# Decoder layer: softcapped self-attention, quantised cross-attention, block-routed feed-forward

A Trainium2 kernel in raw Bass, and a series of changes to it. Each change is traced through the code, then its result is given.

`make_plan` merges three operation streams (self-attention, cross-attention, routed feed-forward) of four batches into one list, and the compute engines walk that list in the same order. The tensor engine fills seven PSUM banks in rotation and raises `filled` once per bank. The scalar and vector engines empty the banks and raise counters, nearly all of them in `sig`, which `claim` waits for before a bank is reused. The sync queue loads weights and per-batch inputs in a fixed order, with waits before it reuses a buffer, and the scalar queue loads the next batch's `xT_s`. Scratch such as `q_tmp` is shared by `context`, `quantise`, `dequantise` and the second layer norm, all on the vector engine, so semaphore waits also order that engine against itself.

## The inputs

The reference program's inputs, by name, type and shape:

~~~text
x: float32 [4, 256, 256]
ctx_2048: float32 [4, 256, 256]
mask_BxSxS2_ff0: float32 [4, 256, 256]
L0_attn_Wqkv: float32 [256, 2560]
L0_attn_Wo: float32 [2048, 256]
L0_xattn_wq: float32 [256, 256]
L0_xattn_bq: float32 [256]
L0_xattn_wk: float32 [256, 256]
L0_xattn_bk: float32 [256]
L0_xattn_wv: float32 [256, 256]
L0_xattn_bv: float32 [256]
L0_xattn_wo: float32 [256, 256]
L0_xattn_bo: float32 [256]
L0_ffn_Wr: float32 [16, 256]
L0_ffn_br: float32 [16]
L0_ffn_W1: float32 [1024, 256]
L0_ffn_W2: float32 [256, 1024]
~~~

## The kernel

This version passes the check below. Parts that the changes do not touch are left out, as marked.

~~~python
from contextlib import ExitStack
import numpy as np
import concourse.bass as bass
from concourse import mybir
F32 = mybir.dt.float32
F32R = mybir.dt.float32r
BF16 = mybir.dt.bfloat16
ACT = mybir.ActivationFunctionType
ALU = mybir.AluOpType
AX_X = mybir.AxisListType.X
P = 128
B, T, C = 4, 256, 256
TT = T // P
CK = C // P
NH, NKV, HD = 16, 2, 128
PAIRS = NH // 2
QUADS = NH // 4
SCALE = 0.08838834764831845
SOFTCAP = 30.0
XH, XD = 16, C // 16
XPAIRS = XH // 2
XW = 2 * XD
NBLK, BLK, TOPK = 16, 64, 4
HID = NBLK * BLK
HT = HID // P
EPS_LN, EPS_Q, QMAX = 1e-5, 1e-8, 127.0
ROUND = 12582912.0
NBANK = 7
NEAR = 3
CONSTS = 12
PIECES = 5
PW = (NH + 2 * NKV) * HD // PIECES
def attention_ops(b):
    ops = [("split_x", b, 0), ("rot", b, 0), ("val", b, 0)]
    for s in range(PAIRS + 6):
        if s < PAIRS:
            ops.append(("rot", b, s + 1))
        j = s - 2
        if 0 <= j < PAIRS:
            ops.append(("near", b, j))
            if j % 2:
                ops.append(("far", b, j // 2))
        j = s - 4
        if 0 <= j < PAIRS:
            ops += [("mix", b, 2 * j), ("mix", b, 2 * j + 1)]
        if 0 <= j - 1 < PAIRS:
            ops.append(("turn", b, j - 1))
        if 0 <= j - 2 < PAIRS:
            ops.append(("proj", b, j - 2))
    return ops + [("norm1", b, 0)]
def cross_ops(b):
    ops = [("ctx", b, 0), ("ctx", b, 1), *(("turn_k", b, i) for i in range(QUADS)),
           ("quant_x", b, 0), ("turn_x", b, 0), ("query", b, 0), ("turn_q", b, 0)]
    for hp in range(XPAIRS + 1):
        if hp < XPAIRS:
            ops.append(("xscore", b, hp))
        if hp % 2 == 0 and hp + 2 < XPAIRS:
            ops.append(("turn_q", b, hp // 2 + 1))
        if hp >= 1:
            ops += [("turn_p", b, 2 * hp - 2), ("turn_p", b, 2 * hp - 1)]
            if hp % 2 == 0:
                ops.append(("xmix", b, hp // 2 - 1))
    return ops + [("turn_o", b, 0), ("turn_o", b, 1), ("quant_o", b, 0), ("turn_ox", b, 0), ("outproj", b, 0)]
def network_ops(b):
    return [(kind, b, 0) for kind in ("turn_z", "route", "turn_r", "turn_m", "hidden", "ffn")]
LENGTH = {"rot": 1.3, "val": 1.3, "near": 0.9, "far": 0.9, "mix": 0.65, "proj": 1.75, "ctx": 1.75,
          "xmix": 1.0, "route": 1.0, "hidden": 7.5, "ffn": 6.9, "split_x": 0.0, "norm1": 0.0, "quant_x": 0.0,
          "quant_o": 0.0, "piece": 0.0}
def sources(op):
    kind, b, i = op
    table = {
        "rot": [("split_x", b, 0, 2.0)],
        "near": [("rot", b, i + 1, 5.0)],
        "far": [("rot", b, 2 * i + 2, 5.0)],
        "mix": [("near", b, i // 2, 3.5), ("far", b, i // 4, 3.5)] if i % 2 else [("near", b, i // 2, 3.5)],
        "turn": [("mix", b, 2 * i + 1, 1.5)],
        "proj": [("turn", b, i, 1.5)],
        "norm1": [("proj", b, PAIRS - 1, 0.5), ("outproj", b - 1, 0, 6.0)],
        "ctx": [("outproj", b - 1, 0, 3.0) if b else ("prep", 0, 1, 5.0)],
        "turn_k": [("ctx", b, 1, 5.0)],
        "quant_x": [("norm1", b, 0, 5.0)],
        "turn_x": [("quant_x", b, 0, 3.5)],
        "query": [("turn_x", b, 0, 1.5)],
        "turn_q": [("query", b, 0, 5.0)],
        "xscore": [("turn_q", b, i // 2, 1.5)],
        "turn_p": [("xscore", b, i // 2, 5.5)],
        "xmix": [("turn_p", b, 4 * i + 3, 1.5)],
        "turn_o": [("xmix", b, QUADS - 1, 1.0)],
        "quant_o": [("turn_o", b, 1, 1.5)],
        "turn_ox": [("quant_o", b, 0, 3.0)],
        "outproj": [("turn_ox", b, 0, 1.5), ("ffn", b - 1, 0, 1.0)],
        "turn_z": [("outproj", b, 0, 6.5)],
        "route": [("turn_z", b, 0, 1.5)],
        "turn_r": [("route", b, 0, 1.0)],
        "turn_m": [("turn_r", b, 0, 6.5)],
        "hidden": [("turn_m", b, 0, 0.5)],
        "ffn": [("hidden", b, 0, 2.0)],
    }
    return [((k, at, n), late) for k, at, n, late in table.get(kind, []) if at >= 0]
def make_plan():
    first = []
    for op in attention_ops(0):
        kind, _, i = op
        if kind == "rot" and i == 0:
            first += [("piece", 0, 0), ("piece", 0, 1)]
        if kind == "rot" and i % 2 and i < PAIRS - 1:
            first.append(("piece", 0, (i + 3) // 2))
        if kind == "turn" and i == PAIRS - 1:
            first += [("prep", 0, 0), ("prep", 0, 1)]
        first.append(op)
    streams = [[op for b in range(B) for op in network_ops(b)],
               [op for b in range(B) for op in cross_ops(b)],
               first + [op for b in range(1, B) for op in attention_ops(b)]]
    end, plan, now = {}, [], 0.0
    heads = streams[2]
    for b in range(B - 1):
        heads.remove(("norm1", b, 0))
        heads.insert(heads.index(("val", b + 1, 0)) + 1, ("norm1", b, 0))
    while any(streams):
        ready = []
        for rank, ops in enumerate(streams):
            if ops and all(source in end for source, _ in sources(ops[0])):
                at = max([end[source] + late for source, late in sources(ops[0])], default=0.0)
                ready.append((max(at, now), rank))
        at, rank = min(ready)
        op = streams[rank].pop(0)
        now = at + LENGTH.get(op[0], 0.45)
        end[op] = now
        plan.append(op)
    return plan
BANKS = {"rot": 1, "val": 1, "near": 1, "far": 1, "mix": 1, "turn": 1, "ctx": 1, "turn_x": 1, "query": 1,
         "turn_k": 1, "turn_q": 1, "xscore": 2, "turn_p": 1, "xmix": 1, "turn_o": 1, "turn_ox": 1,
         "outproj": 1, "turn_z": 1, "route": 1, "turn_r": 1, "turn_m": 1, "hidden": HT, "ffn": 1,
         "prep": 2}
PER = {"x_hi": 1, "x_lo": 1, "roped": 3 * (PAIRS + 1), "rotated": PAIRS + 1, "values": 1,
       "capped": PAIRS + QUADS, "expd": PAIRS + QUADS, "causal": PAIRS + QUADS, "attn_rec": NH,
       "attn": NH, "attn_T": PAIRS, "projected": PAIRS,
       "ln1": 8, "ln2": 11, "ln3": 8, "rstd1": 1, "rstd2": 1, "rstd3": 1,
       "kv": 8, "quant_y": 7, "quant_o": 7, "y_T": 1, "query": 5, "k_T": QUADS, "q_T": QUADS,
       "xmasked": 5 * XPAIRS, "xexp": 4 * XPAIRS, "probs_T_even": XPAIRS, "probs_T_odd": XPAIRS,
       "xout": QUADS, "xattn": 2 * TT, "o_T": 1, "z_T": 1, "logits": 1, "route": 11, "route_exp": 1,
       "mask_T": 1, "gelu": HT // 2, "masked": HT // 2, "stored": 16}
def build_decoder(nc, x, xT, ctxT, mask, wqkv, wo, wkvT, xwq, xwo, xbias, wrT, br, w1T, w2T,
# ... lines 144 to 152 left out
    with ExitStack() as ctx:
        def sb(name, shape, dt=F32, parts=P):
            return ctx.enter_context(nc.sbuf_tensor(name, [parts, *shape], dt))
        def sem(name):
            return ctx.enter_context(nc.semaphore(name))
        banks = [ctx.enter_context(nc.psum_tensor(f"bank{i}", [P, 512], F32)) for i in range(NBANK)]
        acc = ctx.enter_context(nc.psum_tensor("acc", [P, TT, C], F32))
# ... lines 160 to 233 left out
        def count(name, b, i=0):
            return b * PER[name] + i + 1
        def wait_for(eng, name, b, i=0):
            if b >= 0:
                eng.wait_ge(sig[name], count(name, b, i))
        def bank(kind, b, i=0, k=0):
            return banks[where[kind, b, i, k] % NBANK]
        def wait_filled(eng, kind, b, i=0, k=0):
            if b >= 0:
                eng.wait_ge(filled, where[kind, b, i, k] + 1)
        tiles = [(k, i) for k, b_, i in attention_ops(0) if k in ("near", "far")]
        tile_at = {t: n for n, t in enumerate(tiles)}
        def released(key):
            kind, b, i, k = key
            table = {
                "rot": ("roped", 3 * i + 2), "val": ("values", 0),
                "near": ("capped", tile_at.get(("near", i))), "far": ("capped", tile_at.get(("far", i))),
                "mix": ("attn", i), "turn": ("attn_T", i), "ctx": ("kv", 4 * i + 1), "turn_x": ("y_T", 0),
                "query": ("query", 1), "turn_k": ("k_T", i), "turn_q": ("q_T", i),
                "xscore": ("xmasked", 5 * i + 2 * k + 1),
                "turn_p": ("probs_T_odd" if i % 2 else "probs_T_even", i // 2), "xmix": ("xout", i),
                "turn_o": ("xattn", 2 * i + 1), "turn_ox": ("o_T", 0), "outproj": ("ln2", 1),
                "turn_z": ("z_T", 0), "route": ("logits", 0), "turn_r": ("route", 1), "turn_m": ("mask_T", 0),
                "hidden": ("gelu" if k % 2 == 0 else "masked", k // 2), "ffn": ("ln3", 0),
            }
            if kind == "prep":
                return (xw_T_done if k == 0 else xw_scale_done), i + 1
            name, n = table[kind]
            return sig[name], count(name, b, n)
        block = ctx.enter_context(nc.Block())
        @block.sync
        def _(sp):
            rows = lambda a: a.rearrange("(k p) n -> p k n", p=P)
            order = [PIECES - 1, *range(PIECES - 1)]
            def load_tokens(b):
                wait_for(sp, "ln1", b - 1, 7)
                sp.dma_start(x_s[:], rows(x[b])).then_inc(xtok_in, 16)
            def load_context(b):
                wait_filled(sp, "ctx", b - 1, 1)
                sp.dma_start(ctx_s[:], rows(ctxT[b])).then_inc(ctx_in, 16)
            def load_mask(b):
                wait_for(sp, "xmasked", b - 1, 5 * XPAIRS - 2)
                sp.dma_start(mask_s[:], rows(mask[b])).then_inc(mask_in, 16)
            sp.dma_start(xT_s[:], rows(xT[0])).then_inc(x_in, 16)
            sp.dma_start(stage[:, 0], rows(wqkv[:, order[0] * PW:(order[0] + 1) * PW])).then_inc(piece_in[0], 16)
            sp.dma_start(cos_s[:], cos).then_inc(tables_in, 16)
            sp.dma_start(sin_s[:], sin).then_inc(tables_in, 16)
            sp.dma_start(ident_s[:], ident).then_inc(tables_in, 16)
            for n, c in enumerate(order[1:], start=1):
                if n >= 3:
                    sp.wait_ge(piece_lo, n - 2)
                sp.dma_start(stage[:, n % 3], rows(wqkv[:, c * PW:(c + 1) * PW])).then_inc(piece_in[n], 16)
            sp.dma_start(wo_s[:], rows(wo)).then_inc(wo_in, 16)
            load_tokens(0)
            for w, a in enumerate((xwq, xwo)):
                sp.dma_start((z, y1)[w][:], rows(a)).then_inc(xw_in, 16)
            sp.dma_start(bias_s[:].rearrange("p a c -> p (a c)"), xbias.partition_broadcast(P)).then_inc(xbias_in, 16)
            sp.dma_start(wkv_s[:], rows(wkvT)).then_inc(wkv_in, 16)
            load_context(0)
            load_mask(0)
            sp.dma_start(w1_s[:], rows(w1T)).then_inc(ffn_in, 16)
            sp.dma_start(w2_s[:], rows(w2T)).then_inc(ffn_in, 16)
            sp.dma_start(wr_s[:], rows(wrT)).then_inc(route_in, 16)
            sp.dma_start(br_s[:], br).then_inc(route_in, 16)
            for b in range(B):
                if b + 1 < B:
                    load_tokens(b + 1)
                    load_context(b + 1)
                    load_mask(b + 1)
                wait_for(sp, "ln3", b, 7)
                sp.dma_start(rows(out[b]), y3).then_inc(sig["stored"], 16)
            sp.wait_ge(sig["stored"], 16 * B)
        @block.tensor
        def _(pe):
            mm, transpose = nc.tensor.matmul, nc.tensor.transpose
            def claim(kind, b, i=0, k=0):
                n = where[kind, b, i, k]
                if n >= NBANK:
                    pe.wait_ge(*released(used[n - NBANK]))
                return banks[n % NBANK]
            def three_pass(ps, lhs, rhs, k, last):
                for n, (i, j) in enumerate(((0, 0), (0, 1), (1, 0))):
                    ins = mm(ps, lhs[i], rhs[j], start=(k == 0 and n == 0), stop=(last and n == 2))
                return ins
            def rot(b, i):
                ps = claim("rot", b, i)
                wait_for(pe, "x_lo", b)
                pe.wait_ge(piece_lo, 1 if i == 0 else 2 + (i - 1) // 2)
                for m in range(2):
                    c0 = (NH + m if i == 0 else 2 * i - 2 + m) * HD
                    for k in range(CK):
                        w = [a[:, k, c0:c0 + HD] for a in (wq_hi, wq_lo)]
                        ins = three_pass(ps[:, m * T:(m + 1) * T], w, [x_hi[:, k, :], x_lo[:, k, :]], k, k == CK - 1)
                ins.then_inc(filled, 1)
            def val(b):
                ps = claim("val", b)
                wait_for(pe, "x_lo", b)
                c0 = (NH + NKV) * HD
                for t in range(TT):
                    for k in range(CK):
                        xk = [a[:, k, t * P:(t + 1) * P] for a in (x_hi, x_lo)]
                        w = [a[:, k, c0:c0 + NKV * HD] for a in (wq_hi, wq_lo)]
                        ins = three_pass(ps[:, t * C:(t + 1) * C], xk, w, k, k == CK - 1)
                ins.then_inc(filled, 1)
            def near(b, j):
                ps = claim("near", b, j)
                wait_for(pe, "rotated", b, j + 1)
                mm(ps[:, :], k_T[:, j // 4, 0:P], q_T[:, j % 4].rearrange("p h q -> p (h q)"),
                   start=True, stop=True).then_inc(filled, 1)
            def far(b, i):
                ps = claim("far", b, i)
                wait_for(pe, "rotated", b, 2 * i + 2)
                s = (2 * i) % 4
                mm(ps[:].rearrange("p (h q) -> p h q", h=4), k_T[:, i // 2, P:T],
                   q_T[:, s:s + 2, :, P:T].rearrange("p a h q -> p (a h) q"),
                   start=True, stop=True).then_inc(filled, 1)
# ... lines 350 to 364 left out
            def turn(b, j):
                ps = claim("turn", b, j)
                wait_for(pe, "attn", b, 2 * j + 1)
                for m in range(2):
                    for t in range(TT):
                        ins = transpose(ps[:, m * T + t * P:m * T + (t + 1) * P], a_s[:, j % 2, t, m, :], ident_s[:])
                ins.then_inc(filled, 1)
            def proj(b, j):
# ... lines 373 to 382 left out
                ins.then_inc(sig["projected"], 1)
            def prep(i):
                ps = claim("prep", 0, i, 0)[:].bitcast(BF16)
                pe.wait_ge(quant_w, 7 * (i + 1))
# ... lines 387 to 396 left out
            def context(b, t):
                ps = claim("ctx", b, t)
                pe.wait_ge(ctx_in, 16 * (b + 1))
                pe.wait_ge(wkv_in, 16)
                for k in range(CK):
                    ins = mm(ps[:, :], ctx_s[:, k, t * P:(t + 1) * P], wkv_s[:, k, :], start=(k == 0), stop=(k == CK - 1))
                ins.then_inc(filled, 1)
            def turn_ints(kind, b, signal):
                ps = claim(kind, b)[:].bitcast(BF16)
                wait_for(pe, signal, b, 6)
                for k in range(CK):
                    for t in range(TT):
                        ins = transpose(ps[:, k * T + t * P:k * T + (t + 1) * P], q_int[:, t, k * P:(k + 1) * P],
                                        identb_s[:])
                ins.then_inc(filled, 1)
# ... lines 412 to 421 left out
            def stack(kind, b, i):
                ps = claim(kind, b, i)
                if kind == "turn_k":
                    wait_for(pe, "kv", b, 7)
                else:
                    wait_for(pe, "query", b, 4)
# ... lines 428 to 444 left out
            def turn_p(b, h):
                ps = claim("turn_p", b, h)
                hp, m = divmod(h, 2)
                wait_for(pe, "xexp", b, 4 * hp + 2 * m + 1)
                for k in range(TT):
                    for t in range(TT):
                        ins = transpose(ps[:, k * T + t * P:k * T + (t + 1) * P],
                                        xs[:, hp % 2, 2 * m + t, k * P:(k + 1) * P], ident_s[:])
                ins.then_inc(filled, 1)
            def xmix(b, g):
                ps = claim("xmix", b, g)
                wait_for(pe, "probs_T_even", b, 2 * g + 1)
                wait_for(pe, "probs_T_odd", b, 2 * g + 1)
                wait_for(pe, "kv", b, 5)
                for k in range(TT):
                    for m in range(4):
# ... lines 461 to 463 left out
            def turn_o(b, t):
                ps = claim("turn_o", b, t)
                wait_for(pe, "xout", b, QUADS - 1)
                for g in range(QUADS):
                    ins = transpose(ps[:, g * P:(g + 1) * P], xo_T[:, g, t * P:(t + 1) * P], ident_s[:])
                ins.then_inc(filled, 1)
            def turn_z(b):
                ps = claim("turn_z", b)
                wait_for(pe, "ln2", b, 10)
                for k in range(CK):
                    for t in range(TT):
                        ins = transpose(ps[:, k * T + t * P:k * T + (t + 1) * P], z[:, t, k * P:(k + 1) * P], ident_s[:])
                ins.then_inc(filled, 1)
            def route(b):
                ps = claim("route", b)
                wait_for(pe, "z_T", b)
                if b == 0:
                    pe.wait_ge(route_in, 32)
                for k in range(CK):
                    ins = mm(ps[0:NBLK, 0:T], wr_s[:, k, :], z_T[:, k, :], start=(k == 0), stop=(k == CK - 1))
                ins.then_inc(filled, 1)
            def turn_r(b):
                ps = claim("turn_r", b)
                wait_for(pe, "logits", b)
                for t in range(TT):
                    ins = transpose(ps[:, t * NBLK:(t + 1) * NBLK], lg_T[:, t * P:(t + 1) * P],
                                    ident_s[0:NBLK, 0:NBLK])
                ins.then_inc(filled, 1)
            def turn_m(b):
                ps = claim("turn_m", b)[:].bitcast(BF16)
                wait_for(pe, "route", b, 10)
                for t in range(TT):
                    ins = transpose(ps[0:NBLK, t * P:(t + 1) * P], keep[:, t, :], identb_s[:])
                ins.then_inc(filled, 1)
# ... lines 498 to 508 left out
                    wait_for(pe, "mask_T", b)
                    for m in range(2):
                        ins = mm(ps[:, m * T:(m + 1) * T], pick_s[:, 2 * i + m, :], keep_T[:], start=True, stop=True)
                    ins.then_inc(filled, 1)
            def ffn(b):
                ps = claim("ffn", b)
                wait_for(pe, "masked", b, HT // 2 - 1)
                for t in range(TT):
                    for n in range(HT):
                        ins = mm(ps[:, t * C:(t + 1) * C], g_T[:, n, t * P:(t + 1) * P], w2_s[:, n, :],
                                 start=(n == 0), stop=(n == HT - 1))
                ins.then_inc(filled, 1)
            pe.wait_ge(tables_in, 48)
            pe.wait_ge(consts_set, CONSTS)
            for kind, b, i in plan:
                if kind == "rot":
                    rot(b, i)
                elif kind == "val":
                    val(b)
                elif kind == "near":
                    near(b, i)
                elif kind == "far":
                    far(b, i)
                elif kind == "mix":
                    mix(b, i)
                elif kind == "turn":
                    turn(b, i)
                elif kind == "proj":
                    proj(b, i)
                elif kind == "prep":
                    prep(i)
                elif kind == "ctx":
                    context(b, i)
                elif kind == "turn_x":
# ... lines 543 to 572 left out
        def _(act):
            activation, copy = nc.scalar.activation, nc.scalar.copy
            def evacuate(dst, src, kind, b, i, k, name):
                wait_filled(act, kind, b, i, k)
                copy(dst, src).then_inc(sig[name], 1)
            def split_piece(n):
                act.wait_ge(piece_in[n], 16)
                c = PIECES - 1 if n == 0 else n - 1
                copy(wq_hi[:, :, c * PW:(c + 1) * PW], stage[:, n % 3]).then_inc(piece_hi, 1)
            def split_x(b):
                act.wait_ge(x_in, 16 * (b + 1))
                wait_filled(act, "rot", b - 1, PAIRS)
                copy(x_hi[:], xT_s[:]).then_inc(sig["x_hi"], 1)
            def val(b):
                wait_filled(act, "val", b)
                wait_filled(act, "mix", b - 1, NH - 1)
                copy(v_s[:, :, :, 0:HD], bank("val", b)[:].rearrange("p (t g d) -> p t g d", t=TT, g=NKV))\
                    .then_inc(sig["values"], 1)
                if b + 1 < B:
                    wait_for(act, "x_lo", b)
                    act.dma_start(xT_s[:], xT[b + 1].rearrange("(k p) n -> p k n", p=P)).then_inc(x_in, 16)
            def score(kind, b, i):
                n = tile_at[kind, i]
                if kind == "near":
                    dst = p_near[:, i % NEAR].rearrange("p h q -> p (h q)")
                    prev = (b, 2 * (i - NEAR) + 1) if i >= NEAR else (b - 1, 2 * range(i, PAIRS, NEAR)[-1] + 1)
                else:
                    dst = p_far[:, i % 2].rearrange("p h q -> p (h q)")
                    prev = (b, 4 * (i - 2) + 3) if i >= 2 else (b - 1, 4 * (i + QUADS - 2) + 3)
                wait_filled(act, "mix", *prev)
                wait_filled(act, kind, b, i)
                activation(dst, bank(kind, b, i)[:], ACT.Tanh, scale=SCALE / SOFTCAP).then_inc(sig["capped"], 1)
                wait_for(act, "capped", b, n)
                activation(dst, dst, ACT.Exp, scale=SOFTCAP).then_inc(sig["expd"], 1)
            def turn(b, j):
                if j < 2:
                    wait_for(act, "projected", b - 1, PAIRS - 2 + j)
                else:
                    wait_for(act, "projected", b, j - 2)
                evacuate(a_T[:, j % 2].rearrange("p h q -> p (h q)"), bank("turn", b, j)[:], "turn", b, j, 0, "attn_T")
            def prep(i):
                act.wait_ge(filled, where["prep", 0, i, 0] + 1)
                copy(xw_T[:, i].rearrange("p k c -> p (k c)"), bank("prep", 0, i, 0)[:].bitcast(BF16)[:, 0:CK * C])\
                    .then_inc(xw_T_done, 1)
            def stack(kind, b, i, dst, slots, name):
                if i >= slots:
                    wait_filled(act, "xscore", b, 2 * (i - slots) + 1, 1)
                else:
                    wait_filled(act, "xscore", b - 1, 2 * (i - slots + QUADS) + 1, 1)
                evacuate(dst[:, i % slots].rearrange("p a q -> p (a q)"), bank(kind, b, i)[:], kind, b, i, 0, name)
            def xexp(b, hp):
                for n in range(4):
                    wait_for(act, "xmasked", b, 5 * hp + 4)
                    activation(xs[:, hp % 2, n, :], xs[:, hp % 2, n, :], ACT.Exp, bias=xneg[:, hp % 2, n:n + 1])\
                        .then_inc(sig["xexp"], 1)
            def turn_p(b, h):
                if h % 2 == 0:
                    g = h // 4
                    wait_filled(act, "xmix", b if g else b - 1, g - 1 if g else QUADS - 1)
                    evacuate(xp_T[:, (h // 2) % 2, 0].rearrange("p k q -> p (k q)"), bank("turn_p", b, h)[:],
                             "turn_p", b, h, 0, "probs_T_even")
            def route_exp(b):
                wait_for(act, "route", b, 1)
                activation(prob[:], r_in[:], ACT.Exp).then_inc(sig["route_exp"], 1)
            def hidden(b):
                wait_filled(act, "ffn", b - 1)
                for i in range(HT // 2):
                    wait_filled(act, "hidden", b, 0, 2 * i)
                    activation(g_T[:, 2 * i:2 * i + 2, :].rearrange("p t n -> p (t n)"),
                               bank("hidden", b, 0, 2 * i)[:], ACT.Gelu).then_inc(sig["gelu"], 1)
            for kind, b, i in plan:
# ... lines 644 to 669 left out
                elif kind == "xmix":
                    wait_filled(act, "turn_o", b - 1, 1)
                    evacuate(xo_T[:, i, :], bank(kind, b, i)[:, 0:T], kind, b, i, 0, "xout")
                elif kind == "turn_z":
                    wait_filled(act, "hidden", b - 1, 0, HT - 1)
                    evacuate(z_T[:].rearrange("p k q -> p (k q)"), bank(kind, b)[:], kind, b, 0, 0, "z_T")
                elif kind == "route":
                    wait_filled(act, kind, b)
                    activation(lg_T[:], bank(kind, b)[0:NBLK, 0:T], ACT.Identity, bias=br_s[:])\
                        .then_inc(sig["logits"], 1)
# ... lines 680 to 686 left out
        def _(dve):
            v = nc.vector
            def steps(semaphore, base):
                n = [base]
                def do(ins):
                    ins.then_inc(semaphore, 1)
                    n[0] += 1
                def done():
                    dve.wait_ge(semaphore, n[0])
                return do, done
            def split_piece(n):
                dve.wait_ge(piece_hi, n + 1)
                c = PIECES - 1 if n == 0 else n - 1
                cols = slice(c * PW, (c + 1) * PW)
                v.tensor_tensor(wq_lo[:, :, cols], stage[:, n % 3], wq_hi[:, :, cols].bitcast(F32), ALU.subtract)\
                    .then_inc(piece_lo, 1)
            def split_x(b):
                wait_for(dve, "x_hi", b)
                v.tensor_tensor(x_lo[:], xT_s[:], x_hi[:].bitcast(F32), ALU.subtract).then_inc(sig["x_lo"], 1)
            def rope(b, i):
                ps = bank("rot", b, i)[:].rearrange("p (h q) -> p h q", h=2)
# ... lines 708 to 713 left out
                else:
                    j = i - 1
                    wait_filled(dve, "far", *((b, (j - 4) // 2) if j >= 4 else (b - 1, (j + PAIRS - 4) // 2)))
                    dst = q_T[:, j % 4]
                wait_filled(dve, "rot", b, i)
# ... lines 719 to 737 left out
            def layer_norm(n, b, do, done, h, y):
# ... lines 739 to 747 left out
                for t in range(TT):
                    do(v.tensor_scalar(y[:, t, :], h[:, t, :], moments[n][:, t, 0:1], rstd[n][:, t:t + 1],
                                       ALU.subtract, ALU.mult))
            def norm1(b):
                wait_for(dve, "projected", b, PAIRS - 1)
                dve.wait_ge(xtok_in, 16 * (b + 1))
                do, done = steps(sig["ln1"], b * PER["ln1"])
                do(v.tensor_tensor(x_s[:], acc[:], x_s[:], ALU.add))
                wait_for(dve, "ln2", b - 1, 3)
                layer_norm(0, b, do, done, x_s, y1)
            def quantise(src, do, done):
                do(v.tensor_reduce(q_amax[:], src[:], AX_X, ALU.max, apply_absolute_value=True))
                done()
                do(v.tensor_scalar(q_scale[:], q_amax[:], 1.0 / QMAX, EPS_Q, ALU.mult, ALU.max))
                done()
                do(v.reciprocal(q_rs[:], q_scale[:]))
                done()
                for t in range(TT):
                    do(v.tensor_scalar(q_tmp[:, t, :], src[:, t, :], q_rs[:, t:t + 1], QMAX, ALU.mult, ALU.min))
                done()
                do(v.tensor_scalar(q_tmp[:], q_tmp[:], -QMAX, ROUND, ALU.max, ALU.add))
                done()
                do(v.tensor_scalar(q_int[:], q_tmp[:], ROUND, None, ALU.subtract))
            def prep(i):
                src = (z, y1)[i]
                dve.wait_ge(xw_in, 32)
                do, done = steps(quant_w, 7 * i)
                if i:
                    dve.wait_ge(filled, where["prep", 0, 0, 1] + 1)
                quantise(src, do, done)
                done()
                for o in range(CK):
                    v.tensor_scalar(q_tmp[:, o, 0:P], ident_s[:], q_scale[:, o:o + 1], None, ALU.mult)\
                        .then_inc(scale_diag, 1)
                factor = XD ** -0.5 if i == 0 else 1.0
                dve.wait_ge(filled, where["prep", 0, i, 1] + 1)
                v.tensor_scalar(xw_scale[:, i, :], bank("prep", 0, i, 1)[:, 0:C], factor, None, ALU.mult)\
                    .then_inc(xw_scale_done, 1)
                if i == 0:
                    dve.wait_ge(xbias_in, 16)
                    v.tensor_scalar(bias_s[:, 0, :], bias_s[:, 0, :], factor, None, ALU.mult).then_inc(bias_scaled, 1)
            def context(b, t):
                do, done = steps(sig["kv"], b * PER["kv"] + 4 * t)
                wait_filled(dve, "ctx", b, t)
                if t == 0:
                    wait_for(dve, "ln2", b - 1, 10)
                    wait_filled(dve, "xmix", b - 1, QUADS - 1)
                    wait_filled(dve, "turn_q", b - 1, QUADS - 1)
                    if b == 0:
                        dve.wait_ge(xbias_in, 16)
                        dve.wait_ge(filled, where["prep", 0, 1, 1] + 1)
                ps = bank("ctx", b, t)
                do(v.tensor_tensor(q_tmp[:, t, :], ps[:, 0:C], bias_s[:, 1, :], ALU.add))
                do(v.tensor_tensor(xv_s[:, t, :, 0:XD], ps[:, C:2 * C].rearrange("p (h c) -> p h c", h=XH),
                                   bias_s[:, 2, :].rearrange("p (h c) -> p h c", h=XH), ALU.add))
                done()
                k = q_tmp[:, t, :].rearrange("p (h c) -> p h c", h=XH).unsqueeze(2).to_broadcast([P, XH, 2, XD])
                do(v.tensor_copy(parts[:, t, :, 0:4:2, :], k))
                done()
                do(v.tensor_tensor(parts[:, t, :, 1:4:2, :], k, parts[:, t, :, 0:4:2, :].bitcast(F32), ALU.subtract))
            def quant_x(b):
                wait_filled(dve, "turn_ox", b - 1)
                if b == 0:
                    dve.wait_ge(filled, where["prep", 0, 1, 0] + 1)
                do, done = steps(sig["quant_y"], b * PER["quant_y"])
                wait_for(dve, "ln1", b, 7)
                wait_for(dve, "kv", b, 7)
                quantise(y1, do, done)
            def dequantise(ps, w, do):
                for t in range(TT):
                    do(v.scalar_tensor_tensor(q_tmp[:, t, :], ps[:, t * C:(t + 1) * C], q_scale[:, t:t + 1],
                                              xw_scale[:, w, :], ALU.mult, ALU.mult))
            def query(b):
                wait_filled(dve, "query", b)
                if b == 0:
                    dve.wait_ge(xw_scale_done, 2)
                    dve.wait_ge(bias_scaled, 1)
                do, done = steps(sig["query"], b * PER["query"])
                dequantise(bank("query", b), 0, do)
# ... lines 827 to 835 left out
            def xscore(b, hp):
                do, done = steps(sig["xmasked"], b * PER["xmasked"] + 5 * hp)
                if hp >= 2:
                    wait_filled(dve, "turn_p", b, 2 * hp - 3)
                else:
                    wait_filled(dve, "turn_p", b - 1, 2 * (hp + XPAIRS) - 3)
                if hp == 0:
# ... lines 843 to 853 left out
            def turn_p(b, h):
                if h % 2:
                    g = h // 4
                    wait_filled(dve, "xmix", b if g else b - 1, g - 1 if g else QUADS - 1)
                    wait_filled(dve, "turn_p", b, h)
                    v.tensor_copy(xp_T[:, (h // 2) % 2, 1].rearrange("p k q -> p (k q)"), bank("turn_p", b, h)[:])\
                        .then_inc(sig["probs_T_odd"], 1)
            def turn_o(b, t):
                wait_filled(dve, "turn_o", b, t)
                ps = bank("turn_o", b, t)[:].rearrange("p (h w) -> p h w", w=XW)
                rec = xrec[:, t, :].unsqueeze(2)
                v.reciprocal(rec, ps[:, :, XD:XD + 1]).then_inc(sig["xattn"], 1)
                wait_for(dve, "xattn", b, 2 * t)
                v.tensor_tensor(q_tmp[:, t, :].rearrange("p (h c) -> p h c", h=XH), ps[:, :, 0:XD],
                                rec.to_broadcast([P, XH, XD]), ALU.mult).then_inc(sig["xattn"], 1)
            def quant_o(b):
                do, done = steps(sig["quant_o"], b * PER["quant_o"])
                wait_for(dve, "xattn", b, 2 * TT - 1)
                wait_for(dve, "query", b, 4)
                quantise(q_tmp, do, done)
            def outproj(b):
                wait_filled(dve, "outproj", b)
                do, done = steps(sig["ln2"], b * PER["ln2"])
                dequantise(bank("outproj", b), 1, do)
                done()
                do(v.tensor_tensor(q_tmp[:], q_tmp[:], bias_s[:, 3:4, :].to_broadcast([P, TT, C]), ALU.add))
                done()
                do(v.tensor_tensor(q_tmp[:], q_tmp[:], y1[:], ALU.add))
                wait_filled(dve, "turn_z", b - 1)
                wait_for(dve, "ln3", b - 1, 0)
                layer_norm(1, b, do, done, q_tmp, z)
            def router(b):
# ... lines 886 to 893 left out
                do(v.tensor_reduce(r_sum[:], prob[:], AX_X, ALU.add))
                done()
                do(v.reciprocal(r_rec[:], r_sum[:]))
                done()
                do(v.tensor_tensor(prob[:], prob[:], wide(r_rec), ALU.mult))
                done()
                other = prob[:].unsqueeze(2).to_broadcast([P, TT, NBLK, NBLK])
                own = prob[:].unsqueeze(3).to_broadcast([P, TT, NBLK, NBLK])
                do(v.tensor_tensor(above[:], other, own, ALU.is_gt))
                do(v.tensor_tensor(equal[:], other, own, ALU.is_equal))
                done()
                if b == 0:
                    dve.wait_ge(consts_set, CONSTS)
                do(v.tensor_tensor(equal[:], equal[:], before_s[:].unsqueeze(1).to_broadcast([P, TT, NBLK, NBLK]),
                                   ALU.mult))
                done()
                do(v.tensor_tensor(above[:], above[:], equal[:], ALU.add))
                done()
                do(v.tensor_reduce(rank[:], above[:], AX_X, ALU.add))
                done()
                wait_filled(dve, "turn_m", b - 1)
                do(v.tensor_scalar(keep[:], rank[:], TOPK - 0.5, None, ALU.is_lt))
            def hidden(b):
                for i in range(HT // 2):
                    g = g_T[:, 2 * i:2 * i + 2, :].rearrange("p t n -> p (t n)")
                    wait_for(dve, "gelu", b, i)
                    wait_filled(dve, "hidden", b, 0, 2 * i + 1)
                    v.tensor_tensor(g, g, bank("hidden", b, 0, 2 * i + 1)[:], ALU.mult).then_inc(sig["masked"], 1)
            def ffn(b):
                wait_filled(dve, "ffn", b)
                do, done = steps(sig["ln3"], b * PER["ln3"])
                do(v.tensor_tensor(h3.rearrange("p t c -> p (t c)"), bank("ffn", b)[:],
                                   z[:].rearrange("p t c -> p (t c)"), ALU.add))
                if b:
                    dve.wait_ge(sig["stored"], 16 * b)
                layer_norm(2, b, do, done, h3, y3)
            dve.wait_ge(tables_in, 48)
            for kind, b, i in plan:
                if kind == "split_x":
# ... lines 933 to 966 left out
        def _(pool):
            g = nc.gpsimd
            def constants():
                def select(out, pattern, base, channel, op):
                    g.affine_select(out=out, in_=out, compare_op=op, fill=0.0, base=base, pattern=pattern,
                                    channel_multiplier=channel).then_inc(consts_set, 1)
                g.memset(ones[:], 1.0).then_inc(consts_set, 1)
                g.memset(half[:], -0.5).then_inc(consts_set, 1)
                g.memset(v_s[:, :, :, HD:HD + 1], 1.0).then_inc(consts_set, 1)
                g.memset(xv_s[:, :, :, XD:XD + 1], 1.0).then_inc(consts_set, 1)
                g.memset(xv_s[:, :, :, XD + 1:XW], 0.0).then_inc(consts_set, 1)
                g.memset(identb_s[:], 1.0).then_inc(consts_set, 1)
                g.memset(pick_s[:], 1.0).then_inc(consts_set, 1)
                g.memset(before_s[:], 1.0).then_inc(consts_set, 1)
                pool.wait_ge(consts_set, 8)
                select(identb_s[:], [[-1, P]], 0, 1, ALU.is_equal)
                select(before_s[:], [[1, NBLK], [-1, NBLK]], 0, 0, ALU.is_gt)
                select(pick_s[:], [[P, HT], [1, P]], 0, -BLK, ALU.is_ge)
                pool.wait_ge(consts_set, 11)
                select(pick_s[:], [[-P, HT], [-1, P]], BLK - 1, BLK, ALU.is_ge)
            def rotate(b, i):
                n = b * (PAIRS + 1) + i
                dst = k_T[:] if i == 0 else q_T[:, (i - 1) % 4]
                wait_for(pool, "roped", b, 3 * i + 2)
                g.tensor_tensor(dst, dst, rope_t[:, n % 2], ALU.add).then_inc(sig["rotated"], 1)
            def causal(kind, b, i):
                wait_for(pool, "expd", b, tile_at[kind, i])
                p, heads = (p_near[:, i % NEAR, :, 0:P], 2) if kind == "near" else (p_far[:, i % 2], 4)
                g.affine_select(out=p, in_=p, compare_op=ALU.is_ge, fill=0.0, base=0,
                                pattern=[[0, heads], [1, P]], channel_multiplier=-1).then_inc(sig["causal"], 1)
            def inverse_root(n, b, name, step):
                wait_for(pool, name, b, step)
                g.tensor_tensor(rstd[n][:], var_eps[n][:], half[:], ALU.pow).then_inc(sig[f"rstd{n + 1}"], 1)
            constants()
            pool.wait_ge(consts_set, CONSTS)
            for kind, b, i in plan:
                if kind == "rot":
                    rotate(b, i)
                elif kind in ("near", "far"):
                    causal(kind, b, i)
                elif kind == "norm1":
                    inverse_root(0, b, "ln1", 5)
                elif kind == "outproj":
                    inverse_root(1, b, "ln2", 8)
                elif kind == "ffn":
                    inverse_root(2, b, "ln3", 5)
def rope_tables():
    freq = (np.float32(1.0) / np.float32(10000.0) ** (np.arange(0, HD, 2, dtype=np.float32) / np.float32(HD)))
    angle = np.outer(freq.astype(np.float32), np.arange(T, dtype=np.float32)).astype(np.float32)
    cos, sin = np.cos(angle), np.sin(angle)
    return np.concatenate([cos, cos]), np.concatenate([sin, -sin])
def kernel(**inputs):
# ... lines 1019 to 1043 left out
    args = [nc.dram_tensor(k, v.shape, mybir.dt.from_np(v.dtype), kind="ExternalInput").ap() for k, v in arrays.items()]
    out = nc.dram_tensor("out_y", (B, T, C), F32, kind="ExternalOutput").ap()
# ... lines 1046 to 1049 left out
~~~

## The check

Each version is built for the chip and then run in the instruction-level simulator with its race detector on. The run must end, and the outputs must be finite and agree with the reference within bounds. A version can fail by a data race (a PSUM bank conflict among them), a semaphore race, a deadlock, NaN or inf, wrong values, a read of memory that it has not written, or a refusal by the build. The simulator fills memory that was never written with NaN and refuses most reads of bytes that still belong to an earlier tile.

## Change 1, to the kernel above

~~~diff
--- before.py
+++ after.py
@@ -790,7 +790,6 @@
                 do, done = steps(sig["kv"], b * PER["kv"] + 4 * t)
                 wait_filled(dve, "ctx", b, t)
                 if t == 0:
-                    wait_for(dve, "ln2", b - 1, 10)
                     wait_filled(dve, "xmix", b - 1, QUADS - 1)
                     wait_filled(dve, "turn_q", b - 1, QUADS - 1)
                     if b == 0:
@@ -811,7 +810,6 @@
                     dve.wait_ge(filled, where["prep", 0, 1, 0] + 1)
                 do, done = steps(sig["quant_y"], b * PER["quant_y"])
                 wait_for(dve, "ln1", b, 7)
-                wait_for(dve, "kv", b, 7)
                 quantise(y1, do, done)
             def dequantise(ps, w, do):
                 for t in range(TT):
~~~

The change removes two waits from the vector engine's stream: the wait on `ln2` in `context` and the wait on `kv` in `quant_x`. Two things are to be checked: whether `context` writes `q_tmp` only after the previous batch's `layer_norm` has finished reading it, and whether `quantise` writes `q_tmp` only after the last `kv` step has finished reading it.

In `outproj` the call `layer_norm(1, b, do, done, q_tmp, z)` ends with two `v.tensor_scalar` instructions that read `q_tmp`, `ln2` steps 9 and 10 of 0 to 10. They use `rstd[1]`, which Pool computes after step 8. The next batch's `context` writes `q_tmp[:, 0, :]` first. The waits left before that write, for `ctx`, `xmix` and `turn_q`, all name `filled`. In the printed lines the tensor engine waits for step 10 only in `turn_z`, readied 6.5 after `outproj`, while `ctx` is readied 3.0 after it. The plan puts no other vector operation between batch 0's `outproj` and batch 1's `context`, so `filled` says nothing of steps 9 and 10.

Ahead of `quant_x`, the last `kv` step, in `context`, reads `q_tmp` through `k`. `quantise` first writes `q_amax`, `q_scale` and `q_rs`, each followed by `done()`, on a strict FIFO engine. Its `q_tmp` write is ordered.

Batch 1's `context` therefore writes `q_tmp[:, 0, :]` with no wait covering step 9's read of it. On a chip step 10 stands between, and the Trainium skill's VectorE page counts one intervening vector instruction as enough against the read-after-write hazard it measured; the check's rule is what breaks.

Verdict: it fails with a data race.

Result: the version failed with a data race.

~~~text
RaceCondition: Single-core race (core 0)
WRITE(q_tmp) without proper synchronization with prior op READ(q_tmp) which is DVE instruction #279, but this WRITE is only synchronized with DVE instructions through #278.
Prior Instruction I-4582 : DVE TensorScalarPtr wait:S[rstd2]>=1 out=[dt.float32@z_set:[[512, 128], [1, 256]]] in=[dt.float32@q_tmp_set:[[512, 128], [1, 256]], dt.float32@moments2_set:[[4, 128], [1, 1]], dt.float32@rstd2_set:[[2, 128], [1, 1]]] op0=AluOpType.subtract reverse0=False op1=AluOpType.mult reverse1=False apply_transpose=False is_tensor_scalar_addr=False is_scalar_tensor_tensor=False is_tensor_tensor_scan=False negate_second_output=False  update:S[ln2]++1
[cut]
~~~

## Change 2, to the kernel above

~~~diff
--- before.py
+++ after.py
@@ -68,6 +68,7 @@
           "quant_o": 0.0, "piece": 0.0}
 def sources(op):
     kind, b, i = op
+    k = kind
     table = {
         "rot": [("split_x", b, 0, 2.0)],
         "near": [("rot", b, i + 1, 5.0)],
@@ -76,7 +77,7 @@
         "turn": [("mix", b, 2 * i + 1, 1.5)],
         "proj": [("turn", b, i, 1.5)],
         "norm1": [("proj", b, PAIRS - 1, 0.5), ("outproj", b - 1, 0, 6.0)],
-        "ctx": [("outproj", b - 1, 0, 3.0) if b else ("prep", 0, 1, 5.0)],
+        "ctx": [("outproj", b - 1, 0, 3.0)],
         "turn_k": [("ctx", b, 1, 5.0)],
         "quant_x": [("norm1", b, 0, 5.0)],
         "turn_x": [("quant_x", b, 0, 3.5)],
@@ -96,7 +97,7 @@
         "hidden": [("turn_m", b, 0, 0.5)],
         "ffn": [("hidden", b, 0, 2.0)],
     }
-    return [((k, at, n), late) for k, at, n, late in table.get(kind, []) if at >= 0]
+    return [((kind, b_, n), late) for kind, b_, n, late in table.get(k, []) if b_ >= 0]
 def make_plan():
     first = []
     for op in attention_ops(0):
@@ -112,10 +113,6 @@
                [op for b in range(B) for op in cross_ops(b)],
                first + [op for b in range(1, B) for op in attention_ops(b)]]
     end, plan, now = {}, [], 0.0
-    heads = streams[2]
-    for b in range(B - 1):
-        heads.remove(("norm1", b, 0))
-        heads.insert(heads.index(("val", b + 1, 0)) + 1, ("norm1", b, 0))
     while any(streams):
         ready = []
         for rank, ops in enumerate(streams):
@@ -265,6 +262,10 @@
         def _(sp):
             rows = lambda a: a.rearrange("(k p) n -> p k n", p=P)
             order = [PIECES - 1, *range(PIECES - 1)]
+            def load_x(b):
+                if b >= 1:
+                    wait_for(sp, "x_lo", b - 1)
+                sp.dma_start(xT_s[:], rows(xT[b])).then_inc(x_in, 16)
             def load_tokens(b):
                 wait_for(sp, "ln1", b - 1, 7)
                 sp.dma_start(x_s[:], rows(x[b])).then_inc(xtok_in, 16)
@@ -274,7 +275,7 @@
             def load_mask(b):
                 wait_for(sp, "xmasked", b - 1, 5 * XPAIRS - 2)
                 sp.dma_start(mask_s[:], rows(mask[b])).then_inc(mask_in, 16)
-            sp.dma_start(xT_s[:], rows(xT[0])).then_inc(x_in, 16)
+            load_x(0)
             sp.dma_start(stage[:, 0], rows(wqkv[:, order[0] * PW:(order[0] + 1) * PW])).then_inc(piece_in[0], 16)
             sp.dma_start(cos_s[:], cos).then_inc(tables_in, 16)
             sp.dma_start(sin_s[:], sin).then_inc(tables_in, 16)
@@ -291,6 +292,7 @@
             sp.dma_start(wkv_s[:], rows(wkvT)).then_inc(wkv_in, 16)
             load_context(0)
             load_mask(0)
+            load_x(1)
             sp.dma_start(w1_s[:], rows(w1T)).then_inc(ffn_in, 16)
             sp.dma_start(w2_s[:], rows(w2T)).then_inc(ffn_in, 16)
             sp.dma_start(wr_s[:], rows(wrT)).then_inc(route_in, 16)
@@ -299,6 +301,8 @@
                 if b + 1 < B:
                     load_tokens(b + 1)
                     load_context(b + 1)
+                    if b + 2 < B:
+                        load_x(b + 2)
                     load_mask(b + 1)
                 wait_for(sp, "ln3", b, 7)
                 sp.dma_start(rows(out[b]), y3).then_inc(sig["stored"], 16)
@@ -588,9 +592,6 @@
                 wait_filled(act, "mix", b - 1, NH - 1)
                 copy(v_s[:, :, :, 0:HD], bank("val", b)[:].rearrange("p (t g d) -> p t g d", t=TT, g=NKV))\
                     .then_inc(sig["values"], 1)
-                if b + 1 < B:
-                    wait_for(act, "x_lo", b)
-                    act.dma_start(xT_s[:], xT[b + 1].rearrange("(k p) n -> p k n", p=P)).then_inc(x_in, 16)
             def score(kind, b, i):
                 n = tile_at[kind, i]
                 if kind == "near":
@@ -790,7 +791,6 @@
                 do, done = steps(sig["kv"], b * PER["kv"] + 4 * t)
                 wait_filled(dve, "ctx", b, t)
                 if t == 0:
-                    wait_for(dve, "ln2", b - 1, 10)
                     wait_filled(dve, "xmix", b - 1, QUADS - 1)
                     wait_filled(dve, "turn_q", b - 1, QUADS - 1)
                     if b == 0:
@@ -811,7 +811,6 @@
                     dve.wait_ge(filled, where["prep", 0, 1, 0] + 1)
                 do, done = steps(sig["quant_y"], b * PER["quant_y"])
                 wait_for(dve, "ln1", b, 7)
-                wait_for(dve, "kv", b, 7)
                 quantise(y1, do, done)
             def dequantise(ps, w, do):
                 for t in range(TT):
~~~

The change moves the `xT_s` loads to the sync queue, drops the `prep` source of `ctx` and the `norm1` reordering, and removes two vector-engine waits. Two things are to be checked: whether each `load_x` wait on `x_lo` can be met without work queued behind it, and whether the plan places batch 0's `ctx` after the `prep` operations that `context` waits for.

`load_x(0)` waits for nothing. `load_x(1)` waits for `x_lo` at 1, which `split_x` of batch 0 raises from the first transfer on the queue. `load_x(2)` and `load_x(3)` wait for 2 and 3, each fed by the `load_x` before it. None needs work queued behind it.

For batch 0 the source `("outproj", b - 1, 0, 3.0)` is filtered out, so `ctx` is ready at (0.0, 1) against (0.0, 2) for `split_x`. `min(ready)` puts `ctx` first in the plan, ahead of both `prep` operations. `context` would later wait for `prep` behind it, but a circle closes sooner.

The tensor engine stops in its first operation at `pe.wait_ge(ctx_in, 16 * (b + 1))`. `load_context(0)` is queued behind `sp.wait_ge(piece_lo, n - 2)`, which at n = 3 needs `piece_lo` at 1. Only the vector engine's `split_piece` raises it, and that engine's first operation is `context(0, 0)`, waiting for `filled` at 1. The stopped tensor engine owes that increment. The missing `ln2` wait concerns batch 1, never reached.

Verdict: it deadlocks.

Result: the version deadlocked.

~~~text
DeadlockException: Deadlock detected!
simulate(): machine quiescent with 29 timeline(s) still parked — deadlock:
  core 0 I-113: parked on SemWait { wait: SyncWait { sync_type: semaphore, id: 143, ant_name: Some("ctx_in"), wait_mode: sem_ge_imm, wait_value: Some(16), wait_reg: None }, receive_overhead_ns: 12 }
  core 0 I-3146: parked on SemWait { wait: SyncWait { sync_type: semaphore, id: 140, ant_name: Some("filled"), wait_mode: sem_ge_imm, wait_value: Some(4), wait_reg: None }, receive_overhead_ns: 8 }
  core 0 I-3148: parked on DeviceAcquire { device: Engine { engine: Activation, component: WAIT_STAGE }, role: OTHER, parts: DeviceParts { mask: 65535, mode: 0 } }
  core 0 I-3150: parked on DeviceAcquire { device: Engine { engine: Activation, component: WAIT_STAGE }, role: OTHER, parts: DeviceParts { mask: 65535, mode: 0 } }
[cut]
~~~

## Change 3, to the kernel above

~~~diff
--- before.py
+++ after.py
@@ -112,10 +112,6 @@
                [op for b in range(B) for op in cross_ops(b)],
                first + [op for b in range(1, B) for op in attention_ops(b)]]
     end, plan, now = {}, [], 0.0
-    heads = streams[2]
-    for b in range(B - 1):
-        heads.remove(("norm1", b, 0))
-        heads.insert(heads.index(("val", b + 1, 0)) + 1, ("norm1", b, 0))
     while any(streams):
         ready = []
         for rank, ops in enumerate(streams):
@@ -265,6 +261,10 @@
         def _(sp):
             rows = lambda a: a.rearrange("(k p) n -> p k n", p=P)
             order = [PIECES - 1, *range(PIECES - 1)]
+            def load_x(b):
+                if b >= 1:
+                    wait_for(sp, "x_lo", b - 1)
+                sp.dma_start(xT_s[:], rows(xT[b])).then_inc(x_in, 16)
             def load_tokens(b):
                 wait_for(sp, "ln1", b - 1, 7)
                 sp.dma_start(x_s[:], rows(x[b])).then_inc(xtok_in, 16)
~~~

The change leaves each `norm1` at the end of its batch in the plan and defines a function `load_x` on the sync queue. Two things are to be checked: whether every wait in the new plan order depends only on work that can be reached before it, and whether each batch's `xT_s` is still loaded exactly once with `load_x` defined.

`attention_ops` ends with `("norm1", b, 0)`, so the plan now holds `proj(b, 7)`, `norm1(b)`, `split_x(b + 1)` in that order within the attention stream. `norm1(b)` has the sources `proj(b, 7)` and `outproj(b - 1)`; `outproj(b - 1)` needs `norm1(b - 1)` and `ffn(b - 2)`, never batch b. The waits written in `norm1` are `projected`, `xtok_in` and step 3 of the previous `ln2`, and the first and last come from those sources. `load_tokens(b)` follows the store of batch b - 2 on the sync queue and waits for `ln1` of batch b - 1. Both `ffn(b - 2)` and `norm1(b - 1)` precede `outproj(b - 1)`, hence `norm1(b)`. Each of these waits points backwards in the plan.

`load_x` is defined and no line calls it. `sp.dma_start(xT_s[:], rows(xT[0]))` still loads batch 0, and the scalar engine's `val` loads b + 1 under `if b + 1 < B`, three times, after `x_lo`. That makes four transfers, `x_in` 64, against `split_x` waits of 16, 32, 48 and 64.

Verdict: it passes the check.

Result: the version passed the check.

## Change 4, to the kernel above

~~~diff
--- before.py
+++ after.py
@@ -588,9 +588,6 @@
                 wait_filled(act, "mix", b - 1, NH - 1)
                 copy(v_s[:, :, :, 0:HD], bank("val", b)[:].rearrange("p (t g d) -> p t g d", t=TT, g=NKV))\
                     .then_inc(sig["values"], 1)
-                if b + 1 < B:
-                    wait_for(act, "x_lo", b)
-                    act.dma_start(xT_s[:], xT[b + 1].rearrange("(k p) n -> p k n", p=P)).then_inc(x_in, 16)
             def score(kind, b, i):
                 n = tile_at[kind, i]
                 if kind == "near":
@@ -790,7 +787,6 @@
                 do, done = steps(sig["kv"], b * PER["kv"] + 4 * t)
                 wait_filled(dve, "ctx", b, t)
                 if t == 0:
-                    wait_for(dve, "ln2", b - 1, 10)
                     wait_filled(dve, "xmix", b - 1, QUADS - 1)
                     wait_filled(dve, "turn_q", b - 1, QUADS - 1)
                     if b == 0:
@@ -811,7 +807,6 @@
                     dve.wait_ge(filled, where["prep", 0, 1, 0] + 1)
                 do, done = steps(sig["quant_y"], b * PER["quant_y"])
                 wait_for(dve, "ln1", b, 7)
-                wait_for(dve, "kv", b, 7)
                 quantise(y1, do, done)
             def dequantise(ps, w, do):
                 for t in range(TT):
~~~

The change removes the `xT_s` load from the scalar engine's `val`, and the waits on `ln2` in `context` and `kv` in `quant_x`. Two things are to be checked: whether `q_tmp` is rewritten only after its earlier readers on the vector engine have finished, and whether `x_in` reaches `16 * (b + 1)` with batch `b` in `xT_s` for every `split_x`.

In `quantise` three results, `q_amax`, `q_scale` and `q_rs`, are each followed by `done()` before `q_tmp` is written, so the last `kv` step's read is covered on the FIFO vector queue. `context` of batch 1 has no such cover: the last two `v.tensor_scalar` of `layer_norm` read `q_tmp` as `ln2` steps 9 and 10, and its remaining waits name only `filled`. That is a fault, at an operation which follows `outproj` of batch 0.

`x_in` is raised by `sp.dma_start(xT_s[:], rows(xT[0]))`, 16 in all, and the removed lines carried the other three transfers. `split_x(1)` on the scalar engine does `act.wait_ge(x_in, 16 * (b + 1))`, which asks for 32. It stops there, so `x_hi` stays at 1. The vector engine's `split_x(1)` waits for `x_hi` at 2, and the tensor engine's `rot(1, 0)` for `x_lo` at 2.

The plan places `norm1` of batch 0 after `val` of batch 1, so the vector engine never reaches it, nor `quant_x`, `outproj` and batch 1's `context`. The missing transfer stops everything before the `q_tmp` fault.

Verdict: it deadlocks.

Result: the version deadlocked.

~~~text
DeadlockException: Deadlock detected!
simulate(): machine quiescent with 18 timeline(s) still parked — deadlock:
  core 0 I-3229: parked on SemWait { wait: SyncWait { sync_type: semaphore, id: 141, ant_name: Some("x_in"), wait_mode: sem_ge_imm, wait_value: Some(32), wait_reg: None }, receive_overhead_ns: 4 }
  core 0 I-4246: parked on SemWait { wait: SyncWait { sync_type: semaphore, id: 100, ant_name: Some("x_hi"), wait_mode: sem_ge_imm, wait_value: Some(2), wait_reg: None }, receive_overhead_ns: 7 }
  core 0 I-4249: parked on DeviceAcquire { device: Engine { engine: DVE, component: WAIT_STAGE }, role: OTHER, parts: DeviceParts { mask: 65535, mode: 0 } }
[cut]
~~~

## Change 5, to the kernel above

~~~diff
--- before.py
+++ after.py
@@ -811,7 +811,6 @@
                     dve.wait_ge(filled, where["prep", 0, 1, 0] + 1)
                 do, done = steps(sig["quant_y"], b * PER["quant_y"])
                 wait_for(dve, "ln1", b, 7)
-                wait_for(dve, "kv", b, 7)
                 quantise(y1, do, done)
             def dequantise(ps, w, do):
                 for t in range(TT):
~~~

The change removes the wait on `kv` that stands before `quantise` in `quant_x`. Two things are to be checked: whether `quantise` writes `q_tmp` only after the last `kv` step of `context` has finished reading it, and whether the tensor engine's reads of `parts` and `xv_s` are ordered after `context` by waits of their own.

The last `kv` step of `context` reads `q_tmp` through `k` and writes `parts`; no `done()` follows it. `quantise` does not begin with `q_tmp`: it reduces `y1` into `q_amax`, forms `q_scale`, then takes the reciprocal into `q_rs`, with `done()` after each. Its first write of `q_tmp`, to `q_tmp[:, t, :]`, is the fourth step. The Trainium skill's PSUM page calls the vector queue strict FIFO and says that an increment attached to an engine instruction fires on its completion. The three increments waited for belong to instructions queued behind the `kv` step, so its read has ended before `q_tmp` changes. The first three steps touch nothing that `context` reads or writes.

Per `t` the four `kv` steps write `q_tmp`, `xv_s`, the even `parts` and the odd `parts`. For t = 1 they are steps 4 to 7. `stack` has `wait_for(pe, "kv", b, 7)` for `turn_k`, a count of 8b + 8, which includes both last `parts` writes. `xmix` has `wait_for(pe, "kv", b, 5)`, a count of 8b + 6, which includes the second `xv_s` write. Neither passes through `quant_x`.

Verdict: it passes the check.

Result: the version passed the check.

## Change 6, to the kernel above

~~~diff
--- before.py
+++ after.py
@@ -790,7 +790,6 @@
                 do, done = steps(sig["kv"], b * PER["kv"] + 4 * t)
                 wait_filled(dve, "ctx", b, t)
                 if t == 0:
-                    wait_for(dve, "ln2", b - 1, 10)
                     wait_filled(dve, "xmix", b - 1, QUADS - 1)
                     wait_filled(dve, "turn_q", b - 1, QUADS - 1)
                     if b == 0:
~~~

The change removes the wait on the last `ln2` step of the previous batch from `context`. Two things are to be checked: whether the waits left on `xmix` and `turn_q` cover every earlier reader of `xv_s` and `parts`, and whether `context` writes `q_tmp` only after the previous batch's `layer_norm` has finished reading it.

`cross_ops` issues `turn_q` for 0 to 3 and `xmix` for 0 to 3, and `turn_k` comes before them. The waits left in `context` name `turn_q` and `xmix` of batch b - 1 at `QUADS - 1`, the last of each. Matmuls complete in program order, so these counts include every earlier tensor-engine operation on `parts` and `xv_s` of that batch. That place holds.

`q_tmp` has readers on the vector engine itself. In `outproj` it is passed to `layer_norm` as `h`, and the closing `v.tensor_scalar` pair reads `h[:, t, :]` as steps 9 and 10 of the eleven `ln2` steps. The `rstd` they need follows step 8, so the wait for it does not cover the pair itself. `context` then writes `q_tmp[:, 0, :]` behind waits on `filled` alone. The tensor engine learns of step 10 in `turn_z`, readied 6.5 after `outproj`, while `ctx` is readied 3.0 after it. The plan puts no other vector operation between batch 0's `outproj` and batch 1's `context`.

Step 9's read and the new write thus have no semaphore between them. Step 10 is issued in between, which the Trainium skill's VectorE page counts as enough against the read-after-write hazard it measured; the check's rule asks for a semaphore and is broken.

Verdict: it fails with a data race.

Result: the version failed with a data race.

~~~text
RaceCondition: Single-core race (core 0)
WRITE(q_tmp) without proper synchronization with prior op READ(q_tmp) which is DVE instruction #279, but this WRITE is only synchronized with DVE instructions through #278.
Prior Instruction I-4583 : DVE TensorScalarPtr wait:S[rstd2]>=1 out=[dt.float32@z_set:[[512, 128], [1, 256]]] in=[dt.float32@q_tmp_set:[[512, 128], [1, 256]], dt.float32@moments2_set:[[4, 128], [1, 1]], dt.float32@rstd2_set:[[2, 128], [1, 1]]] op0=AluOpType.subtract reverse0=False op1=AluOpType.mult reverse1=False apply_transpose=False is_tensor_scalar_addr=False is_scalar_tensor_tensor=False is_tensor_tensor_scan=False negate_second_output=False  update:S[ln2]++1
[cut]
~~~
